# A change to a kernel

A Trainium2 kernel in raw Bass. Each change is traced through the code before it is run; then its result is given, and at the end why.

## The inputs

From the reference program:

~~~python
kernel_name = 'mk_seq_postln_d2_jaxref_r4_a4c859'
~~~

The reference program's inputs, by name, type and shape:

~~~text
L0_attn_x: float32 [2, 2048, 256]
L0_attn_q_w: float32 [256, 256]
L0_attn_k_w: float32 [256, 256]
L0_attn_v_w: float32 [256, 256]
L0_attn_o_w: float32 [256, 256]
L0_ffn_w_freq_real: float32 [256, 256]
L0_ffn_w_freq_imag: float32 [256, 256]
L0_ffn_bias: float32 [256]
L1_attn_w_qkv: float32 [256, 1536]
L1_attn_b_qkv: float32 [1536]
L1_attn_w_fc: float32 [512, 256]
L1_attn_b_fc: float32 [256]
L1_attn_gamma: float32 [256]
L1_attn_beta: float32 [256]
L1_ffn_centroids: float32 [8, 256]
L1_ffn_ln_g: float32 [8, 256]
L1_ffn_ln_b: float32 [8, 256]
L1_ffn_w1: float32 [8, 256, 1024]
L1_ffn_b1: float32 [8, 1024]
L1_ffn_w2: float32 [8, 1024, 256]
L1_ffn_b2: float32 [8, 256]
~~~

## The kernel

This version passes the check below. Parts that the changes do not touch are left out, as marked.

~~~python
from collections import namedtuple
from contextlib import ExitStack
import numpy as np
import concourse.bass as bass
from concourse import mybir
F32 = mybir.dt.float32
BF16 = mybir.dt.bfloat16
I32 = mybir.dt.int32
ALU = mybir.AluOpType
ACTF = mybir.ActivationFunctionType
X = mybir.AxisListType.X
P = 128
BATCHES, LENGTH, D = 2, 2048, 256
TOKENS = BATCHES * LENGTH
KC = D // P
BLOCKS = TOKENS // P
TILE = 512
BPT = TILE // P
TILES = TOKENS // TILE
HEADS, HD = 16, 16
GH = 4
GROUPS = HEADS // GH
BPB = LENGTH // P
QT = LENGTH // TILE
TPB = TILES // BATCHES
EXTRA = 32
TERMS = [(0, 0), (0, 1), (0, 2), (1, 0), (1, 1), (2, 0)]
MAX_ROWS = (1, 3, 5)
MAXIMA = GH * BPT
H1, DX = 8, 64
PAIRS = H1 * DX // P
EXPERTS, FF = 8, 1024
FC = FF // P
SLOT_TILES = BLOCKS + EXPERTS - 1
ROW = D + 2
# ... lines 36 to 43 stand in the diff
REGION = TOKENS + P
SMALL = 8 + 32 + 64 + 40 + 40 + 8
# ... lines 46 to 51 stand in the diff
AT_P, AT_V = 3 * OPS, 3 * OPS + PRING * 4096
W_BYTES = EXPERTS * KC * FF * 4
# ... lines 54 to 59 stand in the diff
Values = namedtuple("Values", "tile half n bank rested copied")
FoldSpectral = namedtuple("FoldSpectral", "")
# ... lines 62 to 73 stand in the diff
    def __init__(self):
# ... lines 75 to 86 stand in the diff
        self.ring_of[slot] = n
# ... lines 88 to 94 stand in the diff
            self.bank_rested[b] = self.n_split + 1
        else:
            self.bank_copied[b] = self.n_values + 1
        return b, rested, copied
    def project_tile(self, tile):
        self.steps += [TurnX(tile, 0), TurnX(tile, 1)]
        for side in range(2):
            for m in range(KC):
                b, rested, copied = self.bank(True)
                self.steps.append(Project(tile, side, m, self.n_split, b, rested, copied, self.n_split % 4))
                self.n_split += 1
                yield
        for half in range(2):
            b, rested, copied = self.bank(False)
            self.steps.append(Values(tile, half, self.n_values, b, rested, copied))
            self.n_values += 1
            yield
    def max_chunks(self, u):
        self.unit_at = u
# ... lines 114 to 125 stand in the diff
                    yield
            t = self.t_max
            self.t_max += 1
            self.steps.append(Maxima(u, qt, t, n, self.turned_ring.get(t - 2, -1) + 1))
            self.later.append((self.ring_at + TURN_LAG, u, qt, t))
    def send_maxima(self, u, qt, t):
        n, slot, before = self.ring()
        self.turned_ring[t] = n
        self.steps.append(SendMaxima(u, qt, t, n, slot, before))
        self.sent.add((u, qt))
    def all_max_chunks(self):
        for u in range(len(UNITS)):
            yield from self.max_chunks(u)
        while self.later:
            self.send_maxima(*self.later.pop(0)[1:])
    def divide(self, u, qt, t):
        n, slot, before = self.ring()
        self.divided_ring[t] = n
        self.steps.append(Divide(u, qt, t, n, slot, before))
    def run_put_off(self, force=False):
        for entry in list(self.put_off):
            entry[0] -= 1
# ... lines 148 to 168 stand in the diff
    for tile in range(TPB):
# ... lines 170 to 217 stand in the diff
Multiply = namedtuple("Multiply", "n stage g m banks added affine normed")
Begin = namedtuple("Begin", "i stage g eps")
# ... lines 220 to 241 left out
class BackPlan:
    def __init__(self):
        self.steps = []
# ... lines 245 to 255 left out
    def turn(self, stage, g):
        before = {"S": "O", "C": "S", "A": "F"}.get(stage)
        if before and (before, g) not in self.norm_of:
# ... lines 259 to 272 left out
        for half, (b, _, _) in enumerate(uses):
            self.bank_added[b] = 2 * m + half + 1
        normed = self.norm_of["O", g] + 1 if stage == "S" else 0
        self.steps.append(Multiply(self.turn_of[stage, g], stage, g, m, [u[0] for u in uses], [u[1] for u in uses],
                                   [u[2] for u in uses], normed))
# ... lines 278 to 314 left out
        for half in range(2):
# ... lines 316 to 352 left out
def back_plan():
    plan = BackPlan()
    steps = plan.steps
    jobs = [(name[0], int(name[1:])) for name in C_ORDER.split()]
# ... lines 357 to 360 left out
    plan.folds, plan.routes = plan.fold_steps(), plan.route_steps()
    turning = [j for j in jobs if j[0] != "F"]
    plan.turn(*turning.pop(0))
    late = False
    for n, (stage, g) in enumerate(jobs):
        plan.n_job = n
# ... lines 367 to 379 left out
        if not late and BATCHES - 1 in plan.ready:
            steps.append(Experts(False))
            late = True
# ... lines 383 to 385 left out
class Memory:
    def __init__(self, nc, ctx, t, out):
        def sb(name, shape, dt=F32):
            return ctx.enter_context(nc.sbuf_tensor(name, shape, dt))
        self.t = t
        self.big = big = sb("big", [P, BIG // 4])
        def carve(at, shape, dt=F32, parts=P):
            n = int(np.prod(shape)) * (2 if dt == BF16 else 4)
            assert at % 4 == 0 and at + n <= BIG
            v = big[0:parts, at // 4:(at + n) // 4]
            if dt != F32:
                v = v.bitcast(dt)
            if len(shape) > 1:
                names = " ".join(f"a{i}" for i in range(len(shape)))
                v = v.rearrange(f"p ({names}) -> p {names}", **{f"a{i}": s for i, s in enumerate(shape)})
            return v
        self.tok = sb("tok", [P, BLOCKS, ROW])
        self.ident = sb("ident", [P, P])
        self.ident_b = sb("ident_b", [P, P], BF16)
        self.masks = sb("masks", [P, 2, P], BF16)
# ... lines 406 to 409 left out
        self.acc_t = [sb(f"acc_t{i}", [P, TILE]) for i in range(2)]
        self.part_max = [sb(f"part_max{i}", [P, BPT, GH, 4]) for i in range(2)]
        self.neg_max = sb("neg_max", [P, MAXIMA])
        self.max_rest = sb("max_rest", [P, MAXIMA])
        self.max_parts = [sb(f"max_parts{i}", [P, 3, MAXIMA], BF16) for i in range(2)]
        self.max_t = [sb(f"max_t{i}", [3 * MAXIMA, P], BF16) for i in range(2)]
        self.recip_l = sb("recip_l", [P, BPT, GH])
# ... lines 417 to 423 left out
        self.columns = sb("columns", [P, 2 * N_G + N_F])
        self.cent_t = sb("cent_t", [P, KC, EXPERTS])
        self.tile_expert = sb("tile_expert", [1, 40], I32)
        self.position = sb("position", [P, BLOCKS], I32)
# ... lines 428 to 436 stand in the diff
        self.out_rows = out.rearrange("b n d -> (b n) d")
# ... lines 438 to 444 stand in the diff
        self.pad_row = carve(AT_A + 26624, [ROW])
        self.x_t = carve(AT_P, [KC, TOKENS])
        self.folding = {name: carve(AT_SPEC + i * 2048, [KC, D])
                        for i, name in enumerate(("cos", "sin", "nsin", "wr", "wi", "art", "ait"))}
# ... lines 449 to 456 left out
        self.wqk = carve(AT_P, [KC, 2 * H1 * DX])
        self.wfc = carve(AT_P + 8192, [PAIRS, D])
        self.folded_fc = carve(AT_P + 12288, [PAIRS, D])
        self.wv = carve(AT_P + 16384, [KC, H1 * DX])
        self.gram_k_row = carve(AT_P + 20480, [H1 * DX], parts=1)
        self.gram_k = carve(AT_P + 22528, [KC, H1 * DX])
        self.gram = carve(AT_P + 26624, [KC, D + 1])
        self.turned_x = [carve(AT_V + at, [KC, TILE]) for at in (0, 14336)]
# ... lines 465 to 475 left out
        self.before = scratch[:, 320:384].bitcast(BF16)
# ... lines 477 to 480 left out
        self.equal, self.place = ([scratch[:, 112 * w + i * n:112 * w + (i + 1) * n]
                                   .rearrange("p (b e) -> p b e", e=EXPERTS) for w in range(2)] for i in range(2))
# ... lines 483 to 492 left out
        at = AT_V
# ... lines 494 to 511 left out
class Signals:
    def __init__(self, nc, ctx):
        def sem(name):
            return ctx.enter_context(nc.semaphore(name))
# ... lines 516 to 530 left out
        self.v_projected = sem("v_projected")
        self.folded, self.fold_copied = sem("folded"), sem("fold_copied")
# ... lines 533 to 538 stand in the diff
        self.stat, self.moment, self.rooted = sem("stat"), sem("moment"), sem("rooted")
        self.norm_inverse, self.norm_shift, self.normed = sem("norm_inverse"), sem("norm_shift"), sem("normed")
# ... lines 541 to 552 left out
        self.steps, self.hot_set, self.chosen_set = sem("steps"), sem("hot_set"), sem("chosen_set")
        self.counts_taken, self.placed, self.counted = sem("counts_taken"), sem("placed"), sem("counted")
# ... lines 555 to 561 left out
def tensor_front(nc, m, s, plan):
    pe = nc.tensor
    for step in plan.steps:
# ... lines 565 to 578 left out
        elif isinstance(step, Project):
# ... lines 580 to 589 left out
            if step.tile == TPB and step.side == 0:
                pe.wait_ge(s.fold_copied, 3)
# ... lines 592 to 608 left out
        elif isinstance(step, FoldSpectral):
# ... lines 610 to 613 left out
            for terms, b in (((("wr", "cos"), ("wi", "sin")), 2), ((("wi", "cos"), ("wr", "nsin")), 3)):
                for half in range(KC):
                    for i, (l, r) in enumerate(terms):
# ... lines 617 to 620 left out
            pe.wait_ge(s.fold_copied, 2)
            for half in range(KC):
                for i, (l, r) in enumerate((("art", "cos"), ("ait", "nsin"))):
                    for c in range(KC):
                        mm = pe.matmul(m.bank[7][:, half * D:(half + 1) * D], f[l][:, c, half * P:(half + 1) * P],
# ... lines 626 to 652 stand in the diff
            pe.wait_ge(s.xt_by_act, TILES)
            pe.wait_ge(s.xt_by_dve, TILES)
# ... lines 655 to 699 stand in the diff
    loads = [GH + 1 + len(TERMS) * (1 + QT) if i < 3 else 1 + len(TERMS) * (1 + QT) for i in range(u % 3, u + 1, 3)]
    return 16 * sum(loads)
def tensor_back(nc, m, s, plan, front):
    pe = nc.tensor
    b0, b1 = FOLD_BANKS
    for step in plan.steps:
        if isinstance(step, Turn):
            slot = step.n % 2
            if step.n == 0:
                pe.wait_ge(s.ring_taken, front.ring_at)
            if step.normed:
                pe.wait_ge(s.normed, step.normed)
            for c, b in enumerate(TURN_BANKS):
# ... lines 713 to 718 left out
        elif isinstance(step, Multiply):
# ... lines 720 to 724 left out
            elif step.stage == "S":
                pe.wait_ge(s.fold_copied, 5)
# ... lines 727 to 873 left out
        for half in range(2):
# ... lines 875 to 905 left out
def scalar_loads(nc, m, s):
# ... lines 907 to 909 left out
    act.dma_start(m.ident_b[:, :], m.t["c_ident_b"].bitcast(BF16)).then_inc(s.identb_in, 16)
    act.dma_start(m.masks[:, :, :], m.t["c_masks"].bitcast(BF16).rearrange("a p n -> p a n")).then_inc(s.masks_in, 16)
# ... lines 912 to 919 left out
def scalar_front(nc, m, s, plan):
    act = nc.scalar
    for step in plan.steps:
        if isinstance(step, TurnX) and step.half == 0:
            act.wait_ge(s.x_turned, 2 * step.tile + 1)
            act.activation(x_t_view(m, step.tile, 0), turned_view(m, 0), ACTF.Copy).then_inc(s.xt_by_act, 1)
        elif isinstance(step, Project):
            scale = (1.0 / np.sqrt(HD), 1.0)[step.side]
# ... lines 928 to 930 left out
            act.activation(m.parts[step.slot][:, 0, :], m.bank[step.bank], ACTF.Copy,
                           scale=float(scale)).then_inc(s.high, 1)
            act.wait_ge(s.rested, step.n + 1)
            act.activation(m.parts[step.slot][:, 1, :], m.rest[step.slot][:, :], ACTF.Copy).then_inc(s.middle, 1)
        elif isinstance(step, Values):
# ... lines 936 to 938 left out
                act.wait_ge(s.pool_set, 5)
            act.activation(m.v_aug[:, blk:blk + 2, :, 0:HD],
# ... lines 941 to 954 stand in the diff
                   bias=m.eps_col[:, eps:eps + 1]).then_inc(s.rooted, 1)
def scalar_back(nc, m, s, plan):
# ... lines 957 to 959 left out
    for step in plan.steps:
        if isinstance(step, Turn):
            for c, b in enumerate(TURN_BANKS):
# ... lines 963 to 967 left out
                act.activation(m.turned_x[step.n % 2][:, c, :], m.bank[b], ACTF.Copy).then_inc(s.turn_copied, 1)
        elif isinstance(step, Begin):
            root_moments(act, m, s, step.i, BPT, step.eps)
        elif isinstance(step, End):
            j = step.i % 2
            act.wait_ge(s.norm_shift, step.i + 1)
            for r, row in enumerate(m.norm_rows(step.stage, step.g)):
                done = act.activation(row, row, ACTF.Identity, bias=m.shift[:, j, r:r + 1], scale=m.rstd[:, j, r:r + 1])
            done.then_inc(s.normed, 1)
        elif isinstance(step, Affinity):
# ... lines 978 to 980 left out
            act.activation(m.aff_t, m.bank[step.bank][0:EXPERTS, :], ACTF.Copy).then_inc(s.affine_copied, 1)
        elif isinstance(step, TurnValues):
            act.wait_ge(s.wv_turned, step.half + 1)
            act.activation(m.wv_t[:, step.half * 2:step.half * 2 + 2, :].rearrange("p h n -> p (h n)"),
                           m.bank[FOLD_BANKS[step.half]], ACTF.Copy).then_inc(s.wv_copied, 1)
        elif isinstance(step, GramCopy):
            act.wait_ge(s.grammed, step.batch + 1)
            act.activation(m.gram[:, 1, :], m.bank[b1][:, 0:D + 1], ACTF.Copy).then_inc(s.gram_by_act, 1)
# ... lines 989 to 999 left out
def scalar_pads(nc, m, s):
# ... lines 1001 to 1003 left out
    for e in range(1, EXPERTS, 2):
        at = act.value_load(m.pad_at[0:1, e:e + 1], min_val=e * REGION, max_val=e * REGION + TOKENS)
        act.dma_start(m.routed_dram[bass.ds(at, P), :], m.pad_tile[:, :]).then_inc(s.pads_out[1], 16)
# ... lines 1007 to 1015 left out
def scalar_experts(nc, m, s, plan):
# ... lines 1017 to 1019 left out
    def gates(tiles):
        for i in tiles:
            k = i % ROWS_AHEAD
            act.wait_ge(s.rows_in[k], 16 * (i // ROWS_AHEAD + 1))
            act.activation(m.gate[:, k:k + 1], m.xs[k][:, D:D + 1], ACTF.Exp, scale=-1.0).then_inc(s.gate_exp, 1)
# ... lines 1025 to 1048 left out
def vector_front(nc, m, s, plan):
    dve = nc.vector
    dve.memset(m.ones[:, :], 1.0).then_inc(s.vector_set, 1)
    for i, eps in enumerate((1e-5, 1e-6, 1e-5 / 4)):
        dve.memset(m.eps_col[:, i:i + 1], eps).then_inc(s.vector_set, 1)
    for step in plan.steps:
# ... lines 1055 to 1057 left out
        elif isinstance(step, Project):
            scale = (1.0 / np.sqrt(HD), 1.0)[step.side]
# ... lines 1060 to 1062 left out
        elif isinstance(step, FoldSpectral):
            for i, (name, b) in enumerate((("art", 2), ("ait", 3))):
                dve.wait_ge(s.folded, i + 1)
                dve.tensor_scalar(m.folding[name][:, :, :].rearrange("p c n -> p (c n)"), m.bank[b], 1.0 / D, None,
                                  ALU.mult).then_inc(s.fold_copied, 1)
            dve.wait_ge(s.folded, 3)
            dve.tensor_copy(m.spectral[:, :, :].rearrange("p c n -> p (c n)"), m.bank[7]).then_inc(s.fold_copied, 1)
            dve.wait_ge(s.fold_copied, 3)
            for c in range(KC):
# ... lines 1072 to 1082 stand in the diff
                dve.wait_ge(s.max_split, 4 * step.t)
            dve.tensor_reduce(m.neg_max[:, :].rearrange("p (h r) -> p r h", h=GH),
                              m.part_max[step.t % 2][:, :, :, 0:step.qt + 1], X, ALU.max,
                              negate=True).then_inc(s.negated, 1)
            dve.wait_ge(s.negated, step.t + 1)
        elif isinstance(step, SendMaxima):
            dve.wait_ge(s.ring_filled, step.ring + 1)
# ... lines 1090 to 1103 stand in the diff
            dve.reciprocal(m.recip_l[:, :, :], view[:, :, :, HD]).then_inc(s.inverted, 1)
            dve.wait_ge(s.inverted, step.t + 1)
            dve.tensor_tensor(dst, view[:, :, :, 0:HD], m.recip_l[:, :, :].unsqueeze(3)
                              .broadcast_to([P, BPT, GH, HD]), ALU.mult).then_inc(s.ring_taken, 1)
def take_moments(dve, m, s, i, rows):
    j = i % 2
    for r, row in enumerate(rows):
# ... lines 1111 to 1127 left out
def vector_back(nc, m, s, plan):
# ... lines 1129 to 1138 left out
    dve.wait_ge(s.sums_taken, len(UNITS) * QT)
    dve.memset(m.chosen[0], 0.0).then_inc(s.chosen_set, 1)
    dve.wait_ge(s.chosen_set, 1)
    for step in plan.steps:
# ... lines 1143 to 1177 left out
        elif isinstance(step, Parameters):
            o = 2 * N_G + N_F
            dve.wait_ge(s.params_turned, 1)
            dve.tensor_copy(m.columns[:, :], m.bank[b0][:, 0:o]).then_inc(s.params_set, 2)
# ... lines 1182 to 1198 left out
        elif isinstance(step, HeadSoftmax):
            dve.wait_ge(s.head_scored, step.batch + 1)
            for rows in halves:
                dve.tensor_reduce(m.head_stat[rows, 0, :], head_blocks(rows)[0], X, ALU.max).then_inc(s.head_max, 1)
# ... lines 1203 to 1207 left out
        elif isinstance(step, HeadTurn):
            dve.wait_ge(s.head_exped, 2 * (step.batch + 1))
            for rows in halves:
                dve.tensor_reduce(m.head_stat[rows, 1, :], head_blocks(rows)[1], X, ALU.add).then_inc(s.head_total, 1)
# ... lines 1212 to 1257 left out
        elif isinstance(step, PlaceRows):
# ... lines 1259 to 1261 left out
            dve.tensor_tensor(m.place[w], counts, wide(region, wide_group, 1), ALU.add).then_inc(s.counts_taken, 1)
# ... lines 1263 to 1265 left out
            dve.tensor_copy(m.position[:, g * BPT:(g + 1) * BPT], m.row[w]).then_inc(s.placed, 1)
            dve.wait_ge(s.placed, g + 1)
# ... lines 1268 to 1281 left out
    over, weighed = m.final_f
# ... lines 1283 to 1369 left out
def pool_front(nc, m, s, plan):
    pool = nc.gpsimd
    pool.memset(m.pad_row[:, 0:D + 1], 0.0).then_inc(s.pool_set, 1)
    pool.memset(m.pad_row[:, D + 1:ROW].bitcast(I32), NO_TOKEN).then_inc(s.pool_set, 1)
# ... lines 1374 to 1379 stand in the diff
            pool.tensor_tensor(m.parts[step.slot][:, 2, :], m.rest[step.slot][:, :], m.parts[step.slot][:, 1, :],
                               ALU.subtract).then_inc(s.low, 1)
        elif isinstance(step, Maxima):
# ... lines 1383 to 1388 left out
            pool.tensor_tensor(m.max_rest[:, :], m.neg_max[:, :], parts[:, 0, :], ALU.subtract).then_inc(s.max_split, 1)
            pool.wait_ge(s.max_split, 4 * t + 2)
# ... lines 1391 to 1396 stand in the diff
    pool.memset(m.ones_b, 1.0).then_inc(s.onesb_set, 1)
    for step in plan.steps:
# ... lines 1399 to 1410 left out
        elif isinstance(step, PlaceRows):
            g = step.g
            pool.wait_ge(s.placed, g + 1)
            pool.wait_ge(s.normed, step.normed)
            for blk in range(g * BPT, (g + 1) * BPT):
                pool.indirect_dma_start(m.routed_dram, bass.IndirectOffsetOnAxis(ap=m.position[:, blk:blk + 1], axis=0),
# ... lines 1417 to 1426 left out
def sync_front(nc, m, s, plan):
# ... lines 1428 to 1433 left out
    for step in plan.steps:
# ... lines 1435 to 1443 left out
        elif isinstance(step, SendMaxima):
            sp.wait_ge(s.ring_taken, step.ring + 1)
            for a, row in enumerate(MAX_ROWS):
                sp.dma_start(m.q_op[step.u % 3][row:row + 1, step.qt, :, :].rearrange("o h n -> o (h n)"),
                             m.max_t[step.t % 2][a * MAXIMA:(a + 1) * MAXIMA, :]).then_inc(s.max_rows[step.t % 2], 16)
        elif isinstance(step, Residuals):
            sp.wait_ge(s.ring_taken, step.ring)
# ... lines 1451 to 1457 left out
def load_operands(sp, m, s, step):
    u, slot = step.u, step.u % 3
# ... lines 1460 to 1464 left out
    if u < 3:
        if u == 1:
            sp.wait_ge(s.fold_copied, 5)
# ... lines 1468 to 1472 left out
        for h in range(GH):
            sp.dma_start(m.k_op[slot][0:EXTRA, h, :], m.t["c_key_rows"].bitcast(BF16)).then_inc(s.op_in[slot], 16)
    else:
        sp.wait_ge(s.scored, operands_free(u))
    sp.dma_start(m.q_op[slot][0:EXTRA, :, :, :],
                 m.t["c_query_rows"].bitcast(BF16)[:, g, :, :, :]).then_inc(s.op_in[slot], 16)
    for i, (q_part, k_part) in enumerate(TERMS):
        rows = slice(EXTRA + i * HD, EXTRA + (i + 1) * HD)
        q_src, k_src = (m.split_dram[side, part, g * GH * HD:(g + 1) * GH * HD, b * LENGTH:(b + 1) * LENGTH]
                        .rearrange("(h r) n -> r h n", h=GH) for side, part in ((0, q_part), (1, k_part)))
        sp.dma_start(m.k_op[slot][rows, :, :], k_src).then_inc(s.op_in[slot], 16)
        for qt in range(QT):
# ... lines 1485 to 1491 stand in the diff
    sp.wait_ge(s.sums_taken, len(UNITS) * QT)
    sp.wait_ge(s.ring_taken, plan.front_ring)
# ... lines 1494 to 1509 left out
    sp.dma_start(m.before, t["c_before"].bitcast(BF16)).then_inc(s.channel_in, 16)
    sp.dma_start(m.small[:, :], t["c_small"]).then_inc(s.channel_in, 16)
    w2_view = t["L1_ffn_w2"].rearrange("e (c p) n -> p e c n", p=P)
    for step in plan.steps:
# ... lines 1514 to 1534 left out
    for e in range(0, EXPERTS, 2):
        at = sp.value_load(m.pad_at[0:1, e:e + 1], min_val=e * REGION, max_val=e * REGION + TOKENS)
        sp.dma_start(m.routed_dram[bass.ds(at, P), :], m.pad_tile[:, :]).then_inc(s.pads_out[0], 16)
def sync_experts(nc, m, s):
    sp = nc.sync
    def fetch(i):
        k = i % ROWS_AHEAD
        at = sp.value_load(m.tile_row[0:1, i:i + 1], min_val=0, max_val=EXPERTS * REGION)
        if i >= ROWS_AHEAD:
            sp.wait_ge(s.out_done[i % 2], 16 * ((i - ROWS_AHEAD) // 2 + 1))
        sp.dma_start(m.xs[k], m.routed_dram[bass.ds(at, P), :]).then_inc(s.rows_in[k], 16)
# ... lines 1546 to 1604 left out
def bf16_bits(a):
    return (np.ascontiguousarray(a, np.float32).view(np.uint32) >> 16).astype(np.uint16)
def bf16_parts(a):
    out = []
    for _ in range(3):
        part = (np.asarray(a, np.float32).view(np.uint32) & np.uint32(0xFFFF0000)).view(np.float32)
        out.append(part)
        a = (np.asarray(a, np.float32) - part).astype(np.float32)
    return out
def constants():
    i = np.arange(P)
    slopes = np.array([(2.0 ** (-8.0 / HEADS)) ** (h + 1) for h in range(HEADS)], np.float32)
    position = np.arange(LENGTH)
    key_rows = np.zeros((EXTRA, LENGTH), np.float32)
    query_rows = np.zeros((EXTRA, HEADS, LENGTH), np.float32)
    for n, part in enumerate(bf16_parts(slopes)):
        key_rows[2 * n] = position // P * P
        query_rows[2 * n] = part[:, None]
# ... lines 1623 to 1628 stand in the diff
    small[:, 8:40] = P * np.arange(32)
    small[:, 40:104] = (np.arange(8)[None, :] < np.arange(8)[:, None]).reshape(-1)
    small[:, 104:144] = np.arange(40)
    small[:, 144:184] = P * np.arange(40)
    small[:, 184:192] = REGION * np.arange(8)
    return {
        "c_ident": np.eye(P, dtype=np.float32),
        "c_ident_b": bf16_bits(np.eye(P)),
        "c_masks": bf16_bits(np.stack([np.where(i[:, None] > i[None, :], MASKED, 0.0),
                                       np.where(i[None, :] > i[:, None], MASKED, 0.0)])),
        "c_key_rows": bf16_bits(key_rows), "c_query_rows": bf16_bits(query_rows.reshape(EXTRA, GROUPS, GH, QT, TILE).transpose(0, 1, 3, 2, 4)),
        "c_cos": np.cos(angle).astype(np.float32), "c_sin": np.sin(angle).astype(np.float32),
        "c_nsin": (-np.sin(angle)).astype(np.float32),
# ... lines 1642 to 1656 left out
~~~

## The check

Each version is built for the chip and then run in the instruction-level simulator with its race detector on. The run must end, and the outputs must be finite and agree with the reference within bounds. A version can fail by a data race, a semaphore race, a deadlock, NaN or inf, wrong values, a read of memory that it has not written, or a refusal by the build. The simulator fills memory that was never written with NaN and refuses most reads of bytes that still belong to an earlier tile.

## Change 1, to the kernel above

~~~diff
--- before.py
+++ after.py
@@ -36,8 +36,9 @@
 MASKED = -1e30
 N_G, N_F = EXPERTS * KC, EXPERTS * FC
 UNITS = [(b, g) for b in range(BATCHES) for g in range(GROUPS)]
-TURN_LAG = 6
-PULL_A, PULL_B = 3, 1.75
+TURN_LAG = 3
+PULL_A = 1536
+WEIGH_LAG, WEIGH_COST = 5300, 2560
 C_ORDER = "O0 O1 O2 O3 S0 S1 O4 S2 S3 O5 O6 S4 O7 S5 S6 S7"
 GRAM_STEP, FOLD_LAG, ROUTE_LAG = 2, 3, 1
 NO_TOKEN = 1 << 20
@@ -46,6 +47,7 @@
 ROWS_AHEAD, W1_AHEAD = 6, 3
 OPS = 2 * GH * LENGTH * 2
 PRING = 2 * GH
+PLACES = 4
 VBYTES = BLOCKS * HEADS * (HD + 1) * 4
 BIG = 3 * OPS + PRING * 4096 + VBYTES
 AT_A, AT_SPEC = 2 * OPS, OPS
@@ -54,6 +56,7 @@
 AT_X = AT_P - W_BYTES // EXPERTS
 EARLY = (AT_X - W_BYTES) * EXPERTS // W_BYTES
 PROJECT_BANKS = (2, 3, 7)
+SCORE_BANKS, LATE_SCORE_BANKS, SUMS_BANK, MAX_BANKS = (0, 1, 2), (6, 7), 3, ((4, 5), (6, 7))
 TURN_BANKS, PRODUCT_BANKS, ROUTE_BANK, FOLD_BANKS = (0, 1), (2, 3, 4), 5, (6, 7)
 TurnX = namedtuple("TurnX", "tile half")
 Project = namedtuple("Project", "tile side m n bank rested copied slot")
@@ -62,12 +65,13 @@
 Operands = namedtuple("Operands", "u scored")
 PadRow = namedtuple("PadRow", "")
 ClearSums = namedtuple("ClearSums", "")
-Chunk = namedtuple("Chunk", "u qt r heads c width ring slot before")
+Chunk = namedtuple("Chunk", "u qt r heads c width per_bank ring slot before")
 Maxima = namedtuple("Maxima", "u qt t ring turned_before")
 SendMaxima = namedtuple("SendMaxima", "u qt t ring slot before")
-Score = namedtuple("Score", "u qt pieces h n pair before ring_clear first p job")
-Weigh = namedtuple("Weigh", "u qt t pieces piece job first last")
-TakeSums = namedtuple("TakeSums", "t job divided_before")
+Score = namedtuple("Score", "u qt kb q0 heads n bank before ring_clear first place at")
+Select = namedtuple("Select", "place at scored n")
+Weigh = namedtuple("Weigh", "u qt t blocks scored selected first last n")
+TakeSums = namedtuple("TakeSums", "t weighed divided_before")
 Divide = namedtuple("Divide", "u qt t ring slot before")
 Residuals = namedtuple("Residuals", "ring")
 class FrontPlan:
@@ -75,12 +79,17 @@
         self.steps = []
         self.n_bank = self.n_split = self.n_values = 0
         self.bank_rested, self.bank_copied = {}, {}
-        self.ring_slots, self.ring_at, self.ring_of = [0, 1, 2], 0, {}
+        self.ring_slots, self.ring_at, self.ring_of = [0, 1], 0, {}
         self.later, self.put_off = [], []
         self.t_max = 0
         self.turned_ring, self.divided_ring = {}, {}
         self.unit_at = 0
         self.sent = set()
+        self.clock, self.owed = 0, 0
+        self.n_score = self.n_select = self.n_weigh = self.n_place = 0
+        self.place_job = {}
+        self.score_banks, self.bank_at, self.ring_clear = list(SCORE_BANKS), {}, 0
+        self.waiting = []
     def ring(self):
         n, slot = self.ring_at, self.ring_slots[self.ring_at % len(self.ring_slots)]
         before = self.ring_of.get(slot, -1) + 1
@@ -88,7 +97,7 @@
         self.ring_at += 1
         return n, slot, before
     def bank(self, rests):
-        b = PROJECT_BANKS[self.n_bank % 3]
+        b = PROJECT_BANKS[self.n_bank % (2 if self.ring_at else 3)]
         self.n_bank += 1
         rested, copied = self.bank_rested.pop(b, 0), self.bank_copied.pop(b, 0)
         if rests:
@@ -114,12 +123,16 @@
         for qt in range(QT):
             for r in range(BPT):
                 left = (r + 1) * P
-                per = TILE // left if TILE // left in (1, 2, 4) else 1
-                pieces = [((h,), c, TILE) for h in range(GH) for c in range(qt)]
-                pieces += [(tuple(range(h, h + per)), qt, left) for h in range(0, GH, per)]
-                for heads, c, width in pieces:
+                pieces = [((h, h + 1), c, TILE, 1) for c in range(qt) for h in (0, 2)]
+                if left < TILE // 2 + 1:
+                    pieces.append((tuple(range(GH)), qt, left, (4, 2)[r]))
+                else:
+                    pieces += [((h, h + 1), qt, left, 1) for h in (0, 2)]
+                for heads, c, width, per_bank in pieces:
                     n, slot, before = self.ring()
-                    self.steps.append(Chunk(u, qt, r, heads, c, width, n, slot, before))
+                    self.steps.append(Chunk(u, qt, r, heads, c, width, per_bank, n, slot, before))
+                    self.owed -= len(heads) * width
+                    self.clock += len(heads) * width
                     for entry in [e for e in self.later if e[0] <= self.ring_at]:
                         self.later.remove(entry)
                         self.send_maxima(*entry[1:])
@@ -148,21 +161,48 @@
             if force or entry[0] <= 0:
                 self.put_off.remove(entry)
                 self.divide(*entry[1:])
-    def weigh(self, u, qt, t, pieces, job, first, last):
-        for piece in range(2):
-            self.steps.append(Weigh(u, qt, t, pieces, piece, job, first, last))
-            if piece == 1 and last:
-                self.steps.append(TakeSums(t, job, self.divided_ring.get(t - 2, -1) + 1))
-                self.put_off.append([3, u, qt, t])
-            yield
+    def max_work(self, ahead, columns, last_unit):
+        self.owed += columns
+        while self.owed > 0 and self.unit_at <= last_unit:
+            if next(ahead, StopIteration) is StopIteration:
+                break
+        self.owed = min(self.owed, TILE)
+    def score(self, u, qt, block, heads, first, place):
+        kb, q0, at = block
+        bank = self.score_banks[self.n_score % len(self.score_banks)]
+        clear = self.ring_clear if bank in LATE_SCORE_BANKS else 0
+        self.steps.append(Score(u, qt, kb, q0, heads, self.n_score, bank, self.bank_at.get(bank, -1) + 1, clear, first,
+                                place, at))
+        self.bank_at[bank] = self.n_score
+        self.n_score += 1
+        self.clock += len(heads) * (TILE - q0)
+    def select(self, place, at):
+        self.steps.append(Select(place, at, self.n_score, self.n_select))
+        self.n_select += 1
+    def next_place(self, job):
+        place = self.n_place % PLACES
+        self.n_place += 1
+        self.weigh_ready(self.place_job.get(place, -1))
+        self.place_job[place] = job
+        return place
+    def weigh(self, u, qt, t, blocks, scored, selected, first, last):
+        self.steps.append(Weigh(u, qt, t, blocks, scored, selected, first, last, self.n_weigh))
+        self.n_weigh += 1
+        self.clock += WEIGH_COST * len(blocks)
+        if last:
+            self.steps.append(TakeSums(t, self.n_weigh, self.divided_ring.get(t - 2, -1) + 1))
+            self.put_off.append([5, u, qt, t])
+    def weigh_ready(self, until=None):
+        while self.waiting and (self.waiting[0][0] <= self.clock or (until is not None and self.waiting[0][1] <= until)):
+            self.weigh(*self.waiting.pop(0)[2])
 def take(source, n):
     for _ in range(n):
         if next(source, StopIteration) is StopIteration:
             return
-def pairs_of(qt):
-    out = [[(2 * i, 0, 0), (2 * i + 1, 0, TILE)] for i in range(2 * qt)]
+def blocks_of(qt):
     k = qt * BPT
-    return out + [[(k, 0, 0), (k + 1, P, TILE)], [(k + 2, 2 * P, 2 * P), (k + 3, 3 * P, TILE)]]
+    out = [[(2 * i, 0, 0), (2 * i + 1, 0, 0)] for i in range(2 * qt)]
+    return out + [[(k, 0, 0), (k + 1, P, 0)], [(k + 2, 2 * P, 0), (k + 3, 3 * P, 2 * P)]]
 def front_plan():
     plan = FrontPlan()
     steps = plan.steps
@@ -170,48 +210,46 @@
         take(plan.project_tile(tile), 6)
     steps += [Operands(0, 0), FoldSpectral(), Operands(1, 0)]
     ahead = plan.all_max_chunks()
+    take(ahead, 1)
     for tile in range(TPB, TILES):
         for _ in plan.project_tile(tile):
-            take(ahead, PULL_A)
+            plan.max_work(ahead, PULL_A, 0)
     steps += [PadRow(), Operands(2, 0), ClearSums()]
-    waiting, pairs_used, pair_at = None, [0, 1], {}
-    owed, n, job = 0.0, 0, 0
-    ring_clear = 0
+    job = 0
     for u in range(len(UNITS)):
         for qt in range(QT):
             t = u * QT + qt
             while (u, qt) not in plan.sent:
                 take(ahead, 1)
-            if (len(UNITS) - 1, QT - 1) in plan.sent and len(pairs_used) == 2:
-                pairs_used.append(2)
-                plan.ring_slots = [2]
-                ring_clear = max(plan.ring_of[0], plan.ring_of[1]) + 1
-            pairs = pairs_of(qt)
-            for i, pieces in enumerate(pairs):
-                work = plan.weigh(*waiting) if waiting else iter(())
-                for h in range(GH):
-                    pair = pairs_used[n % len(pairs_used)]
-                    clear = ring_clear if pair == 2 else 0
-                    steps.append(Score(u, qt, pieces, h, n, pair, pair_at.get(pair, -1) + 1, clear,
-                                       i == 0 and h == 0, n % PRING, job))
-                    pair_at[pair] = n
-                    n += 1
-                    owed += PULL_B
-                    while owed >= 1:
-                        if plan.unit_at <= u + 1:
-                            take(ahead, 1)
-                        owed -= 1
-                    plan.run_put_off()
-                    if h % 2:
-                        take(work, 1)
-                take(work, 10)
-                waiting = (u, qt, t, pieces, job, i == 0, i == len(pairs) - 1)
+            if (len(UNITS) - 1, QT - 1) in plan.sent and len(plan.score_banks) == 3:
+                plan.score_banks += LATE_SCORE_BANKS
+                plan.ring_slots = [0]
+                plan.ring_clear = plan.ring_of[1] + 1
+            jobs = blocks_of(qt)
+            for i, blocks in enumerate(jobs):
+                narrow, diagonal = i == len(jobs) - 1, i >= len(jobs) - 2
+                placed = []
+                for n, block in enumerate(blocks):
+                    heads = [(h,) for h in range(GH)] if not narrow else [(0, 1), (2, 3)] if n == 0 else [(0, 1, 2, 3)]
+                    if not (narrow and n):
+                        place = plan.next_place(job)
+                    placed.append(block + (place,))
+                    for k, hs in enumerate(heads):
+                        plan.score(u, qt, block, hs, i == 0 and n == 0 and k == 0, place)
+                        plan.max_work(ahead, len(hs) * (TILE - block[1]), u + 1)
+                        plan.run_put_off()
+                        plan.weigh_ready()
+                    if diagonal:
+                        plan.select(place, block[2])
+                selected = plan.n_select if diagonal else 0
+                plan.waiting.append((plan.clock + WEIGH_LAG, job, (u, qt, t, placed, plan.n_score, selected, i == 0,
+                                                                   i == len(jobs) - 1)))
                 job += 1
         if u + 3 < len(UNITS):
-            steps.append(Operands(u + 3, n))
+            steps.append(Operands(u + 3, plan.n_score))
         if u == GROUPS + 1:
             steps.append(Residuals(plan.divided_ring[GROUPS * QT - 1] + 1))
-    take(plan.weigh(*waiting), 10)
+    plan.weigh_ready(job)
     plan.run_put_off(True)
     return plan
 Turn = namedtuple("Turn", "n stage g normed multiplied routed")
@@ -428,9 +466,10 @@
         self.tile_row = sb("tile_row", [1, 40], I32)
         self.pad_at = sb("pad_at", [1, EXPERTS], I32)
         self.head_stat = sb("head_stat", [P, 3, PAIRS])
-        self.pair = [ctx.enter_context(nc.psum_tensor(f"pair{i}", [P, 2 * TILE], F32)) for i in range(3)]
-        single = [ctx.enter_context(nc.psum_tensor(f"single{i}", [P, TILE], F32)) for i in range(2)]
-        self.bank = [half for p in self.pair for half in (p[:, 0:TILE], p[:, TILE:])] + [s[:, :] for s in single]
+        self.pair = [ctx.enter_context(nc.psum_tensor(f"pair{i}", [P, 2 * TILE], F32)) for i in range(4)]
+        self.bank = [half for p in self.pair for half in (p[:, 0:TILE], p[:, TILE:])]
+        self.max_tile = [self.pair[banks[0] // 2] for banks in MAX_BANKS]
+        self.sums = self.bank[SUMS_BANK]
         self.split_dram = nc.dram_tensor("split_dram", [2, 3, D, TOKENS], BF16).ap()
         self.routed_dram = nc.dram_tensor("routed_dram", [EXPERTS * REGION + P, ROW], F32).ap()
         self.x_view = t["L0_attn_x"].rearrange("b (n p) d -> p (b n) d", p=P)
@@ -438,7 +477,7 @@
         self.v_aug = carve(AT_V, [BLOCKS, HEADS, HD + 1])
         self.q_op = [carve(s * OPS, [QT, GH, TILE], BF16) for s in range(3)]
         self.k_op = [carve(s * OPS + OPS // 2, [GH, LENGTH], BF16) for s in range(3)]
-        self.p_ring = [carve(AT_P + i * 4096, [1024]) for i in range(PRING)]
+        self.p_ring = carve(AT_P, [PLACES, GH, TILE])
         self.w_qkv0 = [carve(AT_A + i * 2048, [KC, D]) for i in range(3)]
         self.parts = [carve(AT_A + 6144 + i * 3072, [3, TILE], BF16) for i in range(4)]
         self.rest = [carve(AT_A + 18432 + i * 2048, [TILE]) for i in range(4)]
@@ -533,6 +572,7 @@
         self.ring_filled, self.ring_taken = sem("ring_filled"), sem("ring_taken")
         self.negated, self.max_split = sem("negated"), sem("max_split")
         self.scored, self.exped, self.weighed = sem("scored"), sem("exped"), sem("weighed")
+        self.selected = sem("selected")
         self.sums_cleared, self.sums_taken, self.inverted = sem("sums_cleared"), sem("sums_taken"), sem("inverted")
         self.turned, self.turn_copied, self.turn_used = sem("turned"), sem("turn_copied"), sem("turn_used")
         self.product, self.added = sem("product"), sem("added")
@@ -626,27 +666,31 @@
                                        f[r][:, c, :], start=(i == 0 and c == 0), stop=(i == 1 and c == KC - 1))
             mm.then_inc(s.folded, 1)
         elif isinstance(step, Chunk):
-            slot, b = step.u % 3, 4 + step.slot
+            slot = step.u % 3
             if step.qt == 0 and step.r == 0 and step.heads[0] == 0:
                 pe.wait_ge(s.op_in[slot], operand_bytes(step.u))
             if step.ring == 0:
                 pe.wait_ge(s.masks_in, 16)
                 pe.wait_ge(s.identb_in, 16)
+            if step.ring == 1:
+                pe.wait_ge(s.fold_copied, 3)
             if step.before:
                 pe.wait_ge(s.ring_taken, step.before)
             w = step.width
             for n, h in enumerate(step.heads):
-                mm = pe.matmul(m.bank[b][:, n * w:(n + 1) * w], m.q_op[slot][:, step.qt, h, step.r * P:(step.r + 1) * P],
+                bank = m.bank[MAX_BANKS[step.slot][n // step.per_bank]]
+                o = n % step.per_bank * w
+                mm = pe.matmul(bank[:, o:o + w], m.q_op[slot][:, step.qt, h, step.r * P:(step.r + 1) * P],
                                m.k_op[slot][:, h, step.c * TILE:step.c * TILE + w], start=True, stop=True)
                 if step.c == step.qt:
-                    mm = pe.matmul(m.bank[b][:, (n + 1) * w - P:(n + 1) * w], m.ident_b[:, :], m.masks[:, 1, :],
+                    mm = pe.matmul(bank[:, o + w - P:o + w], m.ident_b[:, :], m.masks[:, 1, :],
                                    start=False, stop=True, skip_group_check=True)
             mm.then_inc(s.ring_filled, 1)
         elif isinstance(step, SendMaxima):
             pe.wait_ge(s.max_split, 4 * (step.t + 1))
             if step.before:
                 pe.wait_ge(s.ring_taken, step.before)
-            pe.transpose(m.bank[4 + step.slot].bitcast(BF16)[0:3 * MAXIMA, 0:P],
+            pe.transpose(m.bank[MAX_BANKS[step.slot][0]].bitcast(BF16)[0:3 * MAXIMA, 0:P],
                          m.max_parts[step.t % 2][:, :, :].rearrange("p a n -> p (a n)"),
                          m.ident_b[:, :]).then_inc(s.ring_filled, 1)
         elif isinstance(step, ClearSums):
@@ -655,45 +699,40 @@
             pe.wait_ge(s.rested, TILES * 2 * KC)
             pe.wait_ge(s.v_copied, TILES * 2)
         elif isinstance(step, Score):
-            slot, t = step.u % 3, step.u * QT + step.qt
+            slot, t, w = step.u % 3, step.u * QT + step.qt, TILE - step.q0
             if step.first:
                 pe.wait_ge(s.max_rows[t % 2], 48 * (t // 2 + 1))
             if step.ring_clear:
                 pe.wait_ge(s.ring_taken, step.ring_clear)
             if step.before:
                 pe.wait_ge(s.exped, step.before)
-            out = m.pair[step.pair]
-            for kb, q0, at in step.pieces:
-                mm = pe.matmul(out[:, at:at + TILE - q0], m.k_op[slot][:, step.h, kb * P:(kb + 1) * P],
-                               m.q_op[slot][:, step.qt, step.h, q0:TILE], start=True, stop=True)
-                if kb >= step.qt * BPT:
-                    mm = pe.matmul(out[:, at:at + P], m.ident_b[:, :], m.masks[:, 0, :],
-                                   start=False, stop=True, skip_group_check=True)
+            for n, h in enumerate(step.heads):
+                mm = pe.matmul(m.bank[step.bank][:, n * w:(n + 1) * w], m.k_op[slot][:, h, step.kb * P:(step.kb + 1) * P],
+                               m.q_op[slot][:, step.qt, h, step.q0:TILE], start=True, stop=True)
             mm.then_inc(s.scored, 1)
         elif isinstance(step, Weigh):
             b, g = UNITS[step.u]
-            kb, q0, at = step.pieces[step.piece]
-            if step.first and step.piece == 0:
+            if step.first:
                 if step.t:
                     pe.wait_ge(s.sums_taken, step.t)
                 else:
                     pe.wait_ge(s.sums_cleared, 1)
-            if step.piece == 0:
-                pe.wait_ge(s.exped, GH * (step.job + 1))
-            for h in range(GH):
-                tile = m.p_ring[(step.job * GH + h) % PRING]
-                mm = pe.matmul(m.bank[7][32 * h:32 * h + HD + 1, q0:TILE], m.v_aug[:, b * BPB + kb, g * GH + h, :],
-                               tile[:, at:at + TILE - q0], start=(step.first and step.piece == 0),
-                               stop=(step.last and step.piece == 1), skip_group_check=True)
-            if step.piece == 1:
-                mm.then_inc(s.weighed, 1)
+            pe.wait_ge(s.exped, step.scored)
+            if step.selected:
+                pe.wait_ge(s.selected, step.selected)
+            for n, (kb, q0, at, place) in enumerate(step.blocks):
+                for h in range(GH):
+                    mm = pe.matmul(m.sums[32 * h:32 * h + HD + 1, q0:TILE], m.v_aug[:, b * BPB + kb, g * GH + h, :],
+                                   m.p_ring[:, place, h, at:at + TILE - q0], start=(step.first and n == 0),
+                                   stop=(step.last and n == 1), skip_group_check=True)
+            mm.then_inc(s.weighed, 1)
         elif isinstance(step, Divide):
             a = step.t % 2
             pe.wait_ge(s.sums_taken, step.t + 1)
             if step.before:
                 pe.wait_ge(s.ring_taken, step.before)
             for r in range(BPT):
-                mm = pe.transpose(m.bank[4 + step.slot][:, r * P:(r + 1) * P], m.acc_t[a][:, r * P:(r + 1) * P],
+                mm = pe.transpose(m.bank[MAX_BANKS[step.slot][0]][:, r * P:(r + 1) * P], m.acc_t[a][:, r * P:(r + 1) * P],
                                   m.ident[:, :])
             mm.then_inc(s.ring_filled, 1)
 def operand_bytes(u):
@@ -941,14 +980,16 @@
                            m.bank[step.bank].rearrange("p (j h d) -> p j h d", j=2, h=HEADS),
                            ACTF.Copy).then_inc(s.v_copied, 1)
         elif isinstance(step, Score):
-            lo, hi = step.pieces[0][2], step.pieces[1][2] + TILE - step.pieces[1][1]
+            w = TILE - step.q0
             act.wait_ge(s.scored, step.n + 1)
-            act.activation(m.p_ring[step.p][:, lo:hi], m.pair[step.pair][:, lo:hi], ACTF.Exp).then_inc(s.exped, 1)
+            act.activation(m.p_ring[:, step.place, step.heads[0]:step.heads[-1] + 1, step.at:step.at + w],
+                           m.bank[step.bank][:, 0:len(step.heads) * w].rearrange("p (h n) -> p h n", n=w),
+                           ACTF.Exp).then_inc(s.exped, 1)
         elif isinstance(step, TakeSums):
-            act.wait_ge(s.weighed, step.job + 1)
+            act.wait_ge(s.weighed, step.weighed)
             if step.t >= 2:
                 act.wait_ge(s.ring_filled, step.divided_before)
-            act.activation(m.acc_t[step.t % 2][:, :], m.bank[7], ACTF.Copy).then_inc(s.sums_taken, 1)
+            act.activation(m.acc_t[step.t % 2][:, :], m.sums, ACTF.Copy).then_inc(s.sums_taken, 1)
 def root_moments(act, m, s, i, rows, eps):
     act.wait_ge(s.moment, i + 1)
     act.activation(m.std[:, i % 2, 0:rows], m.moments[:, i % 2, 0:rows, 1], ACTF.Sqrt,
@@ -1072,11 +1113,13 @@
                 part = m.spectral[:, c, c * P:(c + 1) * P]
                 dve.tensor_tensor(part, part, m.ident[:, :], ALU.add).then_inc(s.fold_copied, 1)
         elif isinstance(step, Chunk):
-            b, n = 4 + step.slot, len(step.heads)
+            n, w = len(step.heads), step.width
+            banks = m.max_tile[step.slot][:, 0:n // step.per_bank * TILE].rearrange("p (b n) -> p b n", n=TILE)
+            if step.per_bank > 1:
+                banks = m.max_tile[step.slot][:, 0:n * w].rearrange("p (h n) -> p h n", n=w)
             dve.wait_ge(s.ring_filled, step.ring + 1)
             dve.tensor_reduce(m.part_max[(step.u * QT + step.qt) % 2][:, step.r, step.heads[0]:step.heads[0] + n, step.c],
-                              m.bank[b][:, 0:n * step.width].rearrange("p (h n) -> p h n", n=step.width), X,
-                              ALU.max).then_inc(s.ring_taken, 1)
+                              banks[:, :, 0:w], X, ALU.max).then_inc(s.ring_taken, 1)
         elif isinstance(step, Maxima):
             dve.wait_ge(s.ring_taken, step.ring + 1)
             if step.t:
@@ -1090,14 +1133,14 @@
             if step.t >= 2:
                 dve.wait_ge(s.max_rows[step.t % 2], 48 * (step.t // 2))
             dve.tensor_copy(m.max_t[step.t % 2][:, :],
-                            m.bank[4 + step.slot].bitcast(BF16)[0:3 * MAXIMA, 0:P]).then_inc(s.ring_taken, 1)
+                            m.bank[MAX_BANKS[step.slot][0]].bitcast(BF16)[0:3 * MAXIMA, 0:P]).then_inc(s.ring_taken, 1)
         elif isinstance(step, ClearSums):
             dve.wait_ge(s.v_copied, TILES * 2)
             dve.wait_ge(s.rested, TILES * 2 * KC)
-            dve.memset(m.bank[7], 0.0).then_inc(s.sums_cleared, 1)
+            dve.memset(m.sums, 0.0).then_inc(s.sums_cleared, 1)
         elif isinstance(step, Divide):
             b, g = UNITS[step.u]
-            view = m.bank[4 + step.slot].rearrange("p (r h n) -> p r h n", r=BPT, h=GH)
+            view = m.bank[MAX_BANKS[step.slot][0]].rearrange("p (r h n) -> p r h n", r=BPT, h=GH)
             blk = b * BPB + step.qt * BPT
             dst = m.tok[:, blk:blk + BPT, g * GH * HD:(g + 1) * GH * HD].rearrange("p r (h n) -> p r h n", h=GH)
             dve.wait_ge(s.ring_filled, step.ring + 1)
@@ -1374,6 +1417,7 @@
     pool.iota(m.tok[:, :, D + 1].bitcast(I32), pattern=[[P, BLOCKS]], base=0, channel_multiplier=1).then_inc(s.pool_set, 1)
     pool.memset(m.tok[:, :, D:D + 1], 1.0).then_inc(s.pool_set, 1)
     pool.memset(m.v_aug[:, :, :, :], 1.0).then_inc(s.pool_set, 1)
+    zero = pool.to_reg(0.0)
     for step in plan.steps:
         if isinstance(step, Project):
             pool.wait_ge(s.middle, step.n + 1)
@@ -1391,6 +1435,11 @@
             pool.tensor_copy(parts[:, 1, :], m.max_rest[:, :]).then_inc(s.max_split, 1)
             pool.wait_ge(s.max_split, 4 * t + 3)
             pool.tensor_tensor(parts[:, 2, :], m.max_rest[:, :], parts[:, 1, :], ALU.subtract).then_inc(s.max_split, 1)
+        elif isinstance(step, Select):
+            weights = m.p_ring[:, step.place, :, step.at:step.at + P]
+            pool.wait_ge(s.exped, step.scored)
+            pool.affine_select(weights, weights, pattern=[[0, GH], [1, P]], compare_op=ALU.is_ge, fill=zero, base=0,
+                               channel_multiplier=-1).then_inc(s.selected, 1)
 def pool_back(nc, m, s, plan):
     pool = nc.gpsimd
     pool.wait_ge(s.sums_taken, len(UNITS) * QT)
@@ -1485,7 +1534,7 @@
             sp.dma_start(m.q_op[slot][rows, qt, :, :],
                          q_src[:, :, qt * TILE:(qt + 1) * TILE]).then_inc(s.op_in[slot], 16)
 def operands_free(u):
-    return (u - 2) * GH * sum(len(pairs_of(qt)) for qt in range(QT))
+    return (u - 2) * sum(2 * qt * 2 * GH + 2 * GH + 3 for qt in range(QT))
 def sync_back(nc, m, s, plan):
     sp = nc.sync
     t = m.t
@@ -1623,6 +1672,10 @@
         key_rows[2 * n + 1] = 1.0
         key_rows[6 + n] = position % P
         query_rows[6 + n] = part[:, None]
+    late = position % P >= P // 2
+    for block in range(BPB):
+        key_rows[9 + block] = np.where((position // P == block) & late, MASKED, 0.0)
+        query_rows[9 + block] = np.where((position // P == block) & ~late, 1.0, 0.0)
     angle = 2 * np.pi * (np.outer(np.arange(D), np.arange(D)) % D) / D
     small = np.zeros((P, SMALL), np.float32)
     small[:, 0:8] = 8 - np.arange(8)
~~~

### Trace

1. Hunks in order.
 - Constants: `TURN_LAG` 6→3, `PULL_A = 1536` columns, `WEIGH_LAG`, `WEIGH_COST`, `PLACES = 4`, and new bank names (scores 0-2, late 6-7, sums 3, maxima pairs 4-5 and 6-7).
 - Tuples and `FrontPlan`: two ring slots, a clock, places, waiting weighs; `bank()` cycles 2 banks once the ring has started.
 - `max_chunks`, `max_work`, `score`, `select`, `next_place`, `weigh_ready`, `blocks_of`, `front_plan`: plan order.
 - `Memory`: four PSUM pairs, `max_tile`, `sums`, `p_ring` as one [4,4,512] view. `Signals`: `selected`.
 - Tensor, scalar, vector: new banks and waits, `masks[:,0]` dropped from scores. Pool: `to_reg`, `affine_select`. `operands_free`. `constants`: rows 9 to 24.

2. Space. PSUM holds 4 pairs of 4 KiB = 16 KiB per partition, exactly the 8 banks. `p_ring` takes 4·4·512·4 = 32768 bytes, equal to `PRING * 4096`, so `AT_V` stays outside it. It shares bytes with `x_t`. The first exp waits on `scored`, whose matmul follows every Project on TensorE.

3. Are the chunk shapes consistent between writer and reader? For r=0, left=128: four heads, per_bank 4, offsets 0,128,256,384 in the first bank; DVE reads `0:n * w` = 0:512. For r=1, w=256, per_bank 2: offsets 0,256 in each bank; DVE reads 0:1024 as 4×256. For r=2, w=384: two heads, one per bank; DVE reads (b n) with n=512, cut to `0:w`. r=3 is the same with 512. The Trainium skill (advanced details) says one instruction may read several PSUM banks. Full chunks `(h, h+1)` for h=0,2 cover `part_max` entries 0..qt-1, and the diagonal ones entry qt. Each mask matmul follows its own start directly, so a later head's start clears bits whose accumulation is finished, and data stays.

4. Do the projection banks clash with the early ring? `take(ahead, 1)` puts ring 0 on banks 4-5 before tile 4. Later projections use 2 and 3, each with its own popped `rested`/`copied` counts. Ring 1 covers bank 7, which the fold wrote; `pe.wait_ge(s.fold_copied, 3)` follows the DVE copy of bank 7. Banks 2 and 3 after the fold: tile 4's existing `fold_copied` 3 wait stands. The entry wait of the fold itself is left out and unchanged. Pull in this phase is 24·1536 = 36864 columns, against 69632 for unit 0, so no chunk reaches slot 2, which shares bytes with `parts`.

5. Does `TURN_LAG` 3 drop a dependency? The shortest t (qt=0) has 1+1+2+2 = 6 chunks, so t's SendMaxima is planned well before Maxima(t+1) and `turned_ring.get(t - 2)` exists. The last one is flushed by `while self.later`.

6. Score banks. Score n=3 goes to bank 0 with before=1, so PE waits `exped` ≥ 1, the read of n=0. First uses of 0-2 follow PE's ClearSums waits on `xt_by_act`, `rested`, `v_copied`. At the switch the list becomes five banks, `bank_at` stays per bank, and 6-7 wait `ring_taken` ≥ `ring_of[1] + 1`. The ring then has slot 0 only, and only Divides remain, on bank 4. Bank 3 is cleared by DVE after `v_copied` and `rested`; the first Weigh waits `sums_cleared`.

7. Score widths. Blocks for qt=0: (0,0,0),(1,128,0) at w 512 and 384, one head each; then (2,256,0) with two heads of 256, and (3,384,256) with four heads of 128. All fit 512 columns. ACT writes `[heads, at:at+w]`: block 3 to 256:384 of the place that block 2 holds in 0:256. Weigh reads `at:at + TILE - q0` = 0:256 and 256:384. These agree.

8. Can a place be overwritten before its Weigh? Places go 0,1 (job 0), 2 (narrow job 1), 3,0 (job 2). The second `next_place` of job 2 finds place 0 owned by job 0, so `weigh_ready(0)` emits job 0's Weigh, unless the clock already has, ahead of that Score. ACT learns this through `scored`: the Trainium skill (TensorE) states that matmuls start and complete in program order, so the Score's increment follows the Weigh's reads. Weigh itself waited for `selected`, so Pool's access is behind it too. Middle trips behave alike, since a place returns only after four allocations. The last jobs are flushed by `weigh_ready(job)`.

9. Is the select ordered and right? Pool waits `exped` ≥ `n_score`, taken after all four heads of the block. `pattern=[[0, GH], [1, P]]`, multiplier -1 gives j - p ≥ 0 kept: key ≤ query, the complement of the old mask `i > column`. The selected columns `at:at+128` are the diagonal ones, since q0 equals the block's own offset. While Pool selects 0:128 of the narrow place, ACT may write 256:384; the bytes are disjoint. Operands are fp32 SBUF, legal for GpSimd. Whether `to_reg(0.0)` takes a float is not stated; zero has the same bits either way.

10. Does an unmasked exp overflow? Key rows 9..24 hold -1e30 for late keys of a block, query rows 1.0 for early queries; they lie above rows 0-8 and below 32. The 64×64 corner therefore goes to exp = 0. What remains non-causal is at most 63 positions ahead: 0.707·63 ≈ 44.5 above the causal bias, below the fp32 exp limit near 88. About 43 remains for content scores, whose size depends on inputs not shown. In chunks the extra term falls only on elements the mask already covers, where -2e30 is finite. The row maximum is unchanged.

11. Sums. `start` is set on the first job's n=0, whose q0 is 0, for each head's own quadrant, covering all 512 columns. TakeSums waits `weighed` ≥ `n_weigh` after the increment; the next t's first Weigh waits `sums_taken` ≥ t. Is Divide(t-2) planned before TakeSums(t)? Job L (last of t-2) is weighed by the scoring of L+3 at latest; the last job of t is at least L+6, so eleven or more `run_put_off` calls lie between, against 5 needed.

12. Operand reload. Scores per unit: 16·qt + 8 + 3 summed gives 96 + 44 = 140. `operands_free` yields the same 140 times (u-2). Unit 3 waits 140, exactly unit 0's scores. `max_work` may start one chunk of unit u+2, whose Operands step is already planned.

13. Deadlock? Every new wait (Select on `exped`, Weigh on `selected`, SendMaxima on `max_split`, the ring 1 Chunk on `fold_copied`) names a step earlier in the one plan all queues follow, so no cycle forms. Residuals uses `divided_ring[15]` at u=5, long planned.

14. Back phase. The first Turn waits `ring_taken` = `front.ring_at`; the last Divide sits behind `sums_taken`, which sits behind all `exped` and `weighed`. Bank 3 is therefore free before a Multiply.

15. Weighing. No fault survives. The riskiest access is ACT's rewrite of a `p_ring` place; `self.weigh_ready(self.place_job.get(place, -1))` closes it. Leftover risk is content-driven overflow in the unmasked triangle and the builder's view of `affine_select` with a register fill. The forecast is a pass.

Verdict before the run: it passes the check (chance of passing: 84 in 100).

### Result

The version passed the check.

## Why change 1 passed

A near version produced NaN or inf:

~~~text
NonfiniteError: dt.float32@pair0_set:[[1024, 128], [1, 512]]_acted has 4 nonfinite elements, 0.006103515625%
~~~

From that version to this one:

~~~diff
--- before.py
+++ after.py
@@ -1673,4 +1673,8 @@
         key_rows[6 + n] = position % P
         query_rows[6 + n] = part[:, None]
+    late = position % P >= P // 2
+    for block in range(BPB):
+        key_rows[9 + block] = np.where((position // P == block) & late, MASKED, 0.0)
+        query_rows[9 + block] = np.where((position // P == block) & ~late, 1.0, 0.0)
     angle = 2 * np.pi * (np.outer(np.arange(D), np.arange(D)) % D) / D
     small = np.zeros((P, SMALL), np.float32)
~~~

The delicate point is that Score no longer adds `m.masks[:, 0, :]` before the exponential. ACT now takes `ACTF.Exp` of the whole diagonal block, and Pool's `affine_select` zeroes the non-causal weights only afterwards. The first head's slope is 2^(-0.5), about 0.707. A key 127 positions ahead of its query would gain about 89.8 over the causal bias, past fp32's exp limit near 88.7.

The rows `key_rows[9 + block]` and `query_rows[9 + block]` prevent this. They add -1e30 where a query in the first half of a block meets a key in the second half of the same block. What stays non-causal is at most 63 positions ahead, about 44.5, and the select removes it. Queries outside the block meet a zero row.

The near version differs only by these rows. Its message names `pair0`, a 128 by 512 operand, with 4 nonfinite elements: 4 / 65536 = 0.0061%. So few elements fit the far corner of a steep head (likely; the message names no head). The later select would have replaced them, but the simulator stops at the activation. The rule comes from the message, and the arithmetic from the code.

On a chip. No chip run of this version is shown, and a pass in the simulator leaves that open.

The trace in hindsight. The forecast was right. Step 10 decided it: it found the corner rows and the 63-position bound, which the near run confirms as the live risk. The final ranking named the `p_ring` rewrite as riskiest instead, but kept overflow as leftover risk. Step 13 has false words. Step 13 lists among "Every new wait" the item "SendMaxima on `max_split`"; `pe.wait_ge(s.max_split, 4 * (step.t + 1))` is an unchanged context line. The counts 140, 36864 and 69632 recount correctly. The result settles, for this build and simulator, the float given to `to_reg(0.0)` and the content headroom of about 43 for the check's inputs. Step 4 rested partly on left-out lines: the fold's entry wait.

To carry over. When a causal mask moves from before an exponential to after it, compute the largest positional bias over the elements now left unmasked and compare it with the fp32 exp limit. A later select does not prevent the simulator's nonfinite error at the activation.
